# A change to a kernel

A Trainium2 kernel in Tile. Each change is traced through the code before it is run; then its result is given, and at the end why.

## The kernel

This version passes the check below.

~~~python
from contextlib import ExitStack
import numpy as np
import concourse.bass as bass
import concourse.tile as tile
from concourse import mybir
from concourse.masks import make_identity
F32 = mybir.dt.float32
F16 = mybir.dt.float16
BF = mybir.dt.bfloat16
U32 = mybir.dt.uint32
AF = mybir.ActivationFunctionType
ALU = mybir.AluOpType
AX = mybir.AxisListType
PSUM = bass.MemoryType.PSUM
DRAM = bass.MemoryType.DRAM
P = 128
NT = 2048
TC = 4
CW = 512
E = 8
CAP = 640
NSC = 9216
def body(tc, A, out, dbg=None):
    nc = tc.nc
    act, dve, pool, pe = nc.scalar, nc.vector, nc.gpsimd, nc.tensor
    def opn(name, **kw):
        es = ExitStack()
        return es, es.enter_context(tc.tile_pool(name=name, bufs=1, reuse_waits="tile", **kw))
    s_cp, cp = opn("cp", side="left")
    s_wp, wp = opn("wp", side="left")
    s_dp = ExitStack()
    dp = s_dp.enter_context(tc.tile_pool(name="dp", bufs=1, space=DRAM))
    s_pt, pt = opn("pt", space=PSUM)
    s_ps, pss = opn("pss", space=PSUM)
    s_b0, lb0 = opn("lb0", side="left")
    s_b1, lb1 = opn("lb1", side="left")
    lb = (lb0, lb1)
    s_a1, la1 = opn("la1", side="right")
    s_a2, la2 = opn("la2", side="right")
    def dump(name, ap):
        if dbg is not None and name in dbg:
            nc.sync.dma_start(dbg[name], ap)
    PT = [pt, 3]
    def psum(name, shape=(P, CW), dt=F32):
        return PT[0].tile(list(shape), dt, tag="t", name=name, bufs=PT[1])
    def mm3(ps, terms, start=True, stop=True):
        n = len(terms)
        for i, (wh, wl, ah, al) in enumerate(terms):
            pe.matmul(ps, lhsT=wh, rhs=ah, start=start and i == 0, stop=False)
            pe.matmul(ps, lhsT=wl, rhs=ah, start=False, stop=False)
        for i, (wh, wl, ah, al) in enumerate(terms):
            pe.matmul(ps, lhsT=wh, rhs=al, start=False, stop=stop and i == n - 1)
    def raw_tile(name):
        return wp.tile([P, 1024], F32, tag="raw", name=name, bufs=4)
    def pair_tile(p, tag, name, bufs):
        return p.tile([P, 2, 2, CW], F16, tag=tag, name=name, bufs=bufs)
    def split_w(hi, lo, src, scale, eng=None):
        if eng is pool:
            pool.tensor_scalar_mul(src, src, scale)
            act.copy(hi, src)
            pool.tensor_tensor(lo, src, hi, ALU.subtract)
            return
        act.activation(hi, src, AF.Copy, scale=scale)
        dve.scalar_tensor_tensor(lo, src, scale, hi, ALU.mult, ALU.subtract)
    def split_ps(dst, m, ps, bias=None, scale=1.0, cols=slice(0, CW)):
        hi, lo = dst[:, m, 0, cols], dst[:, m, 1, cols]
        if bias is not None:
            act.activation(hi, ps, AF.Identity, bias=bias)
            dve.scalar_tensor_tensor(lo, ps, bias, hi, ALU.add, ALU.subtract)
        else:
            act.activation(hi, ps, AF.Copy, scale=scale)
            dve.scalar_tensor_tensor(lo, ps, scale, hi, ALU.mult, ALU.subtract)
    def split_sb(dst, m, src, eng=None, cols=slice(0, CW)):
        act.copy(dst[:, m, 0, cols], src)
        (eng or dve).tensor_tensor(dst[:, m, 1, cols], src, dst[:, m, 0, cols], ALU.subtract)
    fl = lambda a: a.rearrange("p k o -> p (k o)")
    condbc = cp.tile([P, 2, E], F32, name="condbc")
    nc.sync.dma_start(fl(condbc), A["cond"].rearrange("b g -> (b g)").partition_broadcast(P))
    xres = []
    for t in range(TC):
        x_t = cp.tile([P, 2, CW], F32, name=f"xres{t}")
        xres.append(x_t)
    wraw = []
    for g2 in range(4):
        r = raw_tile(f"wc{g2}")
        for i in range(2):
            nc.sync.dma_start(
                r[:, i * 512:(i + 1) * 512], A["wc"][:, g2 * 1024 + i * 512:g2 * 1024 + (i + 1) * 512])
        wraw.append(r)
    qr0 = la1.tile([P, 1024], F32, tag="pf", name="qr0", bufs=2)
    qr1 = la1.tile([P, 1024], F32, tag="pf", name="qr1", bufs=2)
    nc.sync.dma_start(qr0[:, 0:512], A["wqkvm"][:, 0:512])
    for m in range(2):
        nc.sync.dma_start(xres[0][:, m], A["xT"][:, m, 0:CW])
    pb = cp.tile([P, 18], F32, name="pb")
    nc.sync.dma_start(pb, A["pb"])
    nc.sync.dma_start(qr0[:, 512:1024], A["wqkvm"][:, 512:1024])
    nc.sync.dma_start(qr1, A["wqkvm"][:, 1024:2048])
    rope = la2.tile([P, 3, 8, 32], F32, name="rope")
    nc.sync.dma_start(rope.rearrange("p a t i -> p (a t i)"), A["rope"])
    for t in range(1, TC):
        nc.sync.dma_start(xres[t], A["xT"][:, :, t * CW:(t + 1) * CW])
    ident = cp.tile([P, P], F32, name="ident")
    make_identity(nc, ident)
    identb = cp.tile([P, P], BF, name="identb")
    pool.tensor_copy(identb, ident)
    cmask = cp.tile([P, P], BF, name="cmask")
    pool.memset(cmask, 0.0)
    pool.affine_select(out=cmask, in_=cmask, pattern=[[-1, P]], compare_op=ALU.is_ge,
                       fill=-1e30, base=0, channel_multiplier=1)
    tri = cp.tile([P, P], BF, name="tri")
    pool.memset(tri, 1.0)
    pool.affine_select(out=tri, in_=tri, pattern=[[1, P]], compare_op=ALU.is_gt,
                       fill=0.0, base=0, channel_multiplier=-1)
    c64 = cp.tile([64, P], F16, name="c64")
    pool.memset(c64, 64.0)
    onesb = cp.tile([P, P], BF, name="onesb")
    pool.memset(onesb, 1.0)
    zero = cp.tile([P, 256], F16, name="zero")
    pool.memset(zero, 0.0)
    xe = dp.tile([NSC, 512], F16, name="xe")
    eo = dp.tile([E * CAP, 256], F32, name="eo")
    zrow = xe[0:E * CAP].rearrange("(e p n) (g f) -> e p (n g) f", e=E, p=P, g=2)
    def zero_init(e):
        nc.sync.dma_start(zrow[e], zero.unsqueeze(1).to_broadcast([P, 2 * CAP // P, 256]))
    wb = []
    wt0 = la1.tile([P, 1024], F32, tag="ph", name="wt0", bufs=3)
    wt1 = la1.tile([P, 1024], F32, tag="ph", name="wt1", bufs=3)
    def w_bot(b):
        h = la2.tile([P, 2, 256], F16, name=f"wbh{b}")
        l = la2.tile([P, 2, 256], F16, name=f"wbl{b}")
        for k in range(2):
            acc = wt0[:, b * 512 + k * 256:b * 512 + (k + 1) * 256]
            for g in range(E):
                src = wraw[g // 2][:, (g % 2) * 512 + k * 256:(g % 2) * 512 + (k + 1) * 256]
                y = condbc[:, b, g:g + 1]
                if b == 0 and (k == 0 or g > 4):
                    if g == 0:
                        dve.tensor_scalar(acc, src, y, None, ALU.mult)
                    else:
                        dve.scalar_tensor_tensor(acc, src, y, acc, ALU.mult, ALU.add)
                elif g == 0:
                    act.activation(acc, src, AF.Copy, scale=y)
                else:
                    tmp = wt1[:, (g % 4) * 256:(g % 4 + 1) * 256]
                    act.activation(tmp, src, AF.Copy, scale=y)
                    pool.tensor_tensor(acc, acc, tmp, ALU.add)
        for k in range(2):
            acc = wt0[:, b * 512 + k * 256:b * 512 + (k + 1) * 256]
            dve.scalar_tensor_tensor(acc, acc, 32.0, qr0[:, k * 256:(k + 1) * 256], ALU.mult, ALU.mult)
            act.copy(h[:, k], acc)
            dve.tensor_tensor(l[:, k], acc, h[:, k], ALU.subtract)
        wb.append((h, l))
    w_bot(0)
    bs = cp.tile([P, 18], F32, name="bs")
    act.mul(bs[:, 0:2], pb[:, 0:2], 32.0)
    act.mul(bs[:, 2:4], pb[:, 2:4], 0.5)
    act.mul(bs[:, 6:8], pb[:, 6:8], 64.0)
    wqh = la2.tile([P, 2, 768], F16, name="wqh")
    wql = la2.tile([P, 2, 768], F16, name="wql")
    split_w(wqh[:, 0, 0:512], wql[:, 0, 0:512], qr0[:, 512:1024], 16.0)
    split_w(wqh[:, 0, 512:768], wql[:, 0, 512:768], qr1[:, 0:256], 16.0)
    split_w(wqh[:, 1], wql[:, 1], qr1[:, 256:1024], 16.0)
    QK, VS, OS, PO, MX, LT = {}, {}, {}, {}, {}, [None]
    x1s = [None] * TC
    SQ = (0,3)
    LQ = []
    def qkv(t):
        b, j = t // 2, t % 2
        if j == 0:
            QK[b] = la1.tile([P, 4, 2, 1024], F16, tag="qk", name=f"qk{b}", bufs=2)
            VS[b] = la1.tile([P, 8, 2, 256], F16, tag="vs", name=f"vs{b}", bufs=2)
        xs = pair_tile(la2, "x0", f"x0s{t}", 1)
        for m in range(2):
            split_sb(xs, m, xres[t][:, m], dve if t == 0 else pool)
        hs = pair_tile(la2, "hs", f"hs{t}", 2)
        for mo in range(2):
            ps = psum(f"pc{t}{mo}")
            osl = slice(mo * P, (mo + 1) * P)
            h, l = wb[b]
            mm3(ps, [(h[:, k, osl], l[:, k, osl], xs[:, k, 0], xs[:, k, 1]) for k in range(2)])
            split_ps(hs, mo, ps, bias=bs[:, mo:mo + 1])
        dump(f"hs{t}", hs)
        vs = VS[b]
        for tb in range(4):
            kc = 4 * j + tb
            tsl = slice(tb * P, (tb + 1) * P)
            hp_ = [(hs[:, k, 0, tsl], hs[:, k, 1, tsl]) for k in range(2)]
            big = pss.tile([P, 1024], F32, tag="s", name=f"pa{t}{tb}", bufs=2) if t in SQ and tb % 2 else None
            ps = psum(f"pq{t}{tb}") if big is None else big[:, 0:CW]
            mm3(ps, [(*hp_[k], wqh[:, k, 0:512], wql[:, k, 0:512]) for k in range(2)])
            pv = ps.rearrange("p (h d) -> p h d", h=4)
            pr = pv[:, :, 0:64].rearrange("p h (e i) -> p h e i", e=2)
            ra = la2.tile([P, 4, 2, 32], F32, tag="ra", name="ra", bufs=2)
            rb = la2.tile([P, 4, 2, 32], F32, tag="rb", name="rb", bufs=2)
            cs_ = rope[:, 0, kc].unsqueeze(1).unsqueeze(1).to_broadcast([P, 4, 2, 32])
            sn_ = rope[:, 1:3, kc].unsqueeze(1).to_broadcast([P, 4, 2, 32])
            dve.tensor_tensor(ra, pr, cs_, ALU.mult)
            dve.tensor_tensor(rb, pr[:, :, ::-1, :], sn_, ALU.mult)
            lp_ = pool.tensor_tensor(ra, ra, rb, ALU.add)
            qh = la2.tile([P, 4, 2, P], F16, tag="qh", name="qh", bufs=2)
            rv = ra.rearrange("p h e i -> p h (e i)")
            act.copy(qh[:, :, 0, 0:64], rv)
            pool.tensor_tensor(qh[:, :, 1, 0:64], rv, qh[:, :, 0, 0:64], ALU.subtract)
            act.activation(qh[:, :, 0, 64:128], pv[:, :, 64:128], AF.Copy, scale=1.0 / 64)
            dve.scalar_tensor_tensor(qh[:, :, 1, 64:128], pv[:, :, 64:128], 1.0 / 64, qh[:, :, 0, 64:128], ALU.mult, ALU.subtract)
            tr = nc.sync.dma_start_transpose(QK[b].rearrange("p a l t -> p (a l) t")[:, :, kc * P:(kc + 1) * P],
                                        qh.rearrange("p h l d -> p (h l d)"))
            LT[0] = tr = tr.ins
            if t < 2:
                with tc.issue_after(tr):
                    zero_init(4 * t + tb)
            ps = psum(f"pv{t}{tb}", (P, 256)) if big is None else big[:, CW:CW + 256]
            mm3(ps, [(*hp_[k], wqh[:, k, 512:768], wql[:, k, 512:768]) for k in range(2)])
            LQ[:] = [lp_.ins, act.activation(vs[:, kc, 0], ps, AF.Copy, scale=1.0 / 64).ins]
            dve.scalar_tensor_tensor(vs[:, kc, 1], ps, 1.0 / 64, vs[:, kc, 0], ALU.mult, ALU.subtract)
    SC = 1.0 / (64.0 * 128.0)
    LN256 = 5.545177444479562
    def att_scores(b, qt, heads):
        nk = (qt + 1) * P
        nh = len(heads)
        qsl = slice(qt * P, (qt + 1) * P)
        s = pss.tile([P, 1024], F32, tag="s", name=f"s{b}{qt}{heads[0]}", bufs=2)
        for i, hd in enumerate(heads):
            qs, ks = QK[b][:, hd], QK[b][:, 2 + hd]
            for c0 in range(0, nk, CW):
                c1 = min(nk, c0 + CW)
                last = c1 == nk
                o = s[:, i * CW + c0:i * CW + c1]
                pe.matmul(o, lhsT=qs[:, 0, qsl], rhs=ks[:, 0, c0:c1], start=True, stop=False)
                pe.matmul(o, lhsT=qs[:, 0, qsl], rhs=ks[:, 1, c0:c1], start=False, stop=False)
                pe.matmul(o, lhsT=qs[:, 1, qsl], rhs=ks[:, 0, c0:c1], start=False, stop=not last)
                if last:
                    pe.matmul(s[:, i * CW + nk - P:i * CW + nk], lhsT=identb, rhs=cmask, start=False, stop=True)
        if heads[0] == 0:
            MX[b, qt] = la1.tile([P, 4, 2], F32, tag="mx", name=f"mx{b}{qt}", bufs=4)
        mx = MX[b, qt]
        h0 = heads[0]
        if nh == 2:
            dve.tensor_reduce(mx[:, 0], s.rearrange("p (h n) -> p h n", h=2)[:, :, 0:nk], AX.X, ALU.max)
        else:
            dve.tensor_reduce(mx[:, 0, h0:h0 + 1], s[:, 0:nk], AX.X, ALU.max)
        dve.tensor_scalar(mx[:, 1, h0:h0 + nh], mx[:, 0, h0:h0 + nh], -SC, LN256, ALU.mult, ALU.add)
        pf = la1.tile([P, 1024], F32, tag="pf", name="pf", bufs=2)
        ph = la1.tile([P, 2048], F16, tag="ph", name="ph", bufs=3)
        phv = ph[:, 0:nh * 2 * nk].rearrange("p (h l n) -> p h l n", h=nh, l=2)
        pfv = pf[:, 0:nh * nk].rearrange("p (h n) -> p h n", h=nh)
        for i, hd in enumerate(heads):
            act.activation(pfv[:, i], s[:, i * CW:i * CW + nk], AF.Exp, bias=mx[:, 1, hd:hd + 1], scale=SC,
                           accum_out=mx[:, 2, hd:hd + 1])
        act.copy(phv[:, :, 0], pfv)
        half = 0 if nh * nk < 512 else (nk * 5 // 8 // 32 * 32 if nh == 1 else nk // 2)
        if half:
            dve.tensor_tensor(phv[:, :, 1, 0:half], pfv[:, :, 0:half], phv[:, :, 0, 0:half], ALU.subtract)
        pool.tensor_tensor(phv[:, :, 1, half:nk], pfv[:, :, half:nk], phv[:, :, 0, half:nk], ALU.subtract)
        pT = la1.tile([P, 16, P], F16, tag="pT", name="pT", bufs=3)
        nc.sync.dma_start_transpose(pT[:, 0:nh * 2 * (qt + 1)], ph[:, 0:nh * 2 * nk])
        return pT
    def att_out(b, qt, heads, pT):
        vs = VS[b]
        if (b, qt // 4) not in OS:
            OS[b, qt // 4] = pair_tile(la1, "os", f"os{b}{qt // 4}", 2)
        if heads[0] == 0:
            PO[b, qt] = pss.tile([P, 2, P], F32, tag="o", name=f"po{b}{qt}", bufs=1)
        po = PO[b, qt]
        n = qt + 1
        for i, hd in enumerate(heads):
            vsl = slice(hd * P, (hd + 1) * P)
            o = i * 2 * n
            mm3(po[:, hd], [(pT[:, o + kc], pT[:, o + n + kc], vs[:, kc, 0, vsl], vs[:, kc, 1, vsl]) for kc in range(n)])
        if heads[-1] == 1:
            mx = MX[b, qt]
            dve.reciprocal(mx[:, 3], mx[:, 2])
            on = la1.tile([P, 2, P], F32, tag="on", name=f"on{b}{qt}", bufs=1)
            oq = la1.tile([P, 2, 2, P], F16, tag="oq", name=f"oq{b}{qt}", bufs=2)
            dve.tensor_tensor(on, po, mx[:, 3].unsqueeze(2).to_broadcast([P, 2, P]), ALU.mult)
            act.copy(oq[:, :, 0], on)
            dve.tensor_tensor(oq[:, :, 1], on, oq[:, :, 0], ALU.subtract)
            dst = OS[b, qt // 4].rearrange("p h l q -> p (h l) q")[:, :, (qt % 4) * P:(qt % 4 + 1) * P]
            nc.sync.dma_start_transpose(dst, oq.rearrange("p h l q -> p (h l q)"))
    def att_proj(b, j, cols):
        t = 2 * b + j
        os_ = OS[b, j]
        if x1s[t] is None:
            x1s[t] = pair_tile(lb[b], "x1", f"x1s{t}", 2)
        for mo in range(2):
            ps = pss.tile([P, CW], F32, tag="o", name=f"pw{t}{mo}{cols.start}", bufs=1)[:, cols]
            osl = slice(mo * P, (mo + 1) * P)
            mm3(ps, [(woh[:, k, osl], wol[:, k, osl], os_[:, k, 0, cols], os_[:, k, 1, cols]) for k in range(2)])
            xr = xres[t][:, mo, cols]
            dve.scalar_tensor_tensor(xr, ps, 1.0 / 128, xr, ALU.mult, ALU.add)
            split_sb(x1s[t], mo, xr, cols=cols)
        if cols.stop == CW:
            dump(f"x1_{t}", xres[t])
    def attention(b, order, lag=2):
        seq = []
        for qt in order:
            seq += [(qt, (0, 1))] if qt < 4 else [(qt, (0,)), (qt, (1,))]
        pts = {}
        for i in range(len(seq) + lag):
            if i < len(seq):
                pts[i] = att_scores(b, *seq[i])
            if i >= lag:
                qt, heads = seq[i - lag]
                att_out(b, qt, heads, pts.pop(i - lag))
                if heads[-1] == 1:
                    j, r4 = qt // 4, qt % 4
                    if (b, j) == (1, 1):
                        if r4 % 2:
                            att_proj(b, j, slice((r4 - 1) * P, (r4 + 1) * P))
                    elif r4 == 3:
                        att_proj(b, j, slice(0, CW))
    qkv(0)
    lq0 = LQ[:]
    w_bot(1)
    qkv(1)
    r = raw_tile("rwo")
    woh = la1.tile([P, 2, 256], F16, name="woh")
    wol = la1.tile([P, 2, 256], F16, name="wol")
    with tc.issue_after(LT[0]):
        nc.sync.dma_start(r[:, 0:512], A["wo"])
    split_w(fl(woh), fl(wol), r[:, 0:512], 16.0)
    lt1 = LT[0]
    attention(0, range(8))
    qkv(2)
    qkv(3)
    s_a2.close()
    s_c2, hp = opn("hp", side="left")
    WgT = cp.tile([P, 2, E], F32, name="WgT")
    nc.sync.dma_start(WgT, A["WgT"])
    iota8 = cp.tile([P, E], F32, name="iota8")
    nc.sync.dma_start(iota8, A["iota8"].partition_broadcast(P))
    trash = cp.tile([P, 2, 16], F32, name="trash")
    nc.sync.dma_start(trash, A["trash"])
    gidx = cp.tile([P, 2, 16], U32, name="gidx")
    gates = cp.tile([P, 2, 16], F32, name="gates")
    cum = cp.tile([P, 17, E], BF, name="cum")
    dve.memset(cum[:, 0], 0.0)
    scat = []
    c2w = {}
    CE = (dve,pool)
    def c2_weights(b):
        lp = lb[b]
        r = nc.sync.value_load(cix[0:1, b, 0:1], min_val=0, max_val=7)
        bpk = lp.tile([P, 266], F32, name=f"bpk{b}")
        nc.sync.dma_start(bpk, A["bpk"][bass.ds(r, 1)].rearrange("o p f -> p (o f)"))
        wsp = lp.tile([P, 4096], F16, name=f"c2w{b}")
        wdn_hi = lp.tile([P, 4, 264], F16, name=f"wdnh{b}")
        wdn_lo = lp.tile([P, 4, 264], F16, name=f"wdnl{b}")
        for c in range(4):
            rw = raw_tile(f"c2r{b}{c}")
            nc.sync.dma_start(rw, A["c2"][bass.ds(r, 1), :, c * 1024:(c + 1) * 1024].rearrange("o p f -> p (o f)"))
            if c < 2:
                split_w(wsp[:, c * 2048:c * 2048 + 1024], wsp[:, c * 2048 + 1024:(c + 1) * 2048], rw, 64.0, CE[b])
            elif c == 2:
                split_w(wdn_hi[:, :, 0:256], wdn_lo[:, :, 0:256], rw.rearrange("p (k o) -> p k o", k=4), 64.0, CE[b])
            else:
                pm = psum(f"pm{b}", (P, 4, E))
                for hc in range(4):
                    for k in range(2):
                        pe.matmul(pm[:, hc], lhsT=rw[:, k * 512 + hc * P:k * 512 + (hc + 1) * P], rhs=WgT[:, k],
                                  start=k == 0, stop=k == 1)
                split_w(wdn_hi[:, :, 256:264], wdn_lo[:, :, 256:264], pm, 64.0)
        bdx = raw_tile(f"bdx{b}")
        brow = bdx[:, 512:776]
        dve.tensor_scalar_mul(brow[:, 0:256], bpk[:, 10:266], 64.0)
        bdk = bdx[:, 0:256].rearrange("p (k m) -> p k m", k=2)
        dve.tensor_copy(bdk, bpk[:, 8:10].unsqueeze(2).to_broadcast([P, 2, P]))
        pl = psum(f"pl{b}", (P, E))
        for k in range(2):
            pe.matmul(pl, lhsT=bdk[:, k], rhs=WgT[:, k], start=k == 0, stop=k == 1)
        dve.tensor_scalar_mul(brow[:, 256:264], pl, 64.0)
        bw = lp.tile([64, 264], F16, name=f"bw{b}")
        dve.memset(bw, 0.0)
        act.copy(bw[0:1], brow[0:1])
        act.copy(bw[32:33], brow[32:33])
        dve.tensor_tensor(bw[32:33], brow[32:33], bw[32:33], ALU.subtract)
        bx = lp.tile([P, 12], F32, name=f"bx{b}")
        dve.tensor_scalar_mul(bx[:, 0:8], bpk[:, 0:8], 64.0)
        dve.tensor_scalar_mul(bx[:, 8:12], bpk[:, 0:4], 0.5)
        c2w[b] = (wsp, wdn_hi, wdn_lo, bw, bx)
    def route(t, b0, nb, zt, lg, ps):
        jb = 4 * t + b0
        jsl = slice(jb, jb + nb)
        rp = (hp, hp, cp)[t] if t < 3 else lw
        lm = rp.tile([P, nb, E], F32, tag=f"lm{max(t, 1)}", name=f"lm{jb}", bufs=2)
        li = hp.tile([P, nb, E], U32, tag="li", name="li", bufs=2)
        for i in range(nb):
            dve.max(lm[:, i], lg[b0 + i])
            dve.max_index(li[:, i], lm[:, i], lg[b0 + i])
        lf = rp.tile([P, 2, nb], F32, tag=f"lf{max(t, 1)}", name=f"lf{jb}", bufs=2)
        dve.tensor_copy(lf, li[:, :, 0:2].rearrange("p t k -> p k t"))
        oh = hp.tile([P, 2, nb, E], F32, tag="oh", name="oh", bufs=2)
        dve.tensor_tensor(oh, iota8.unsqueeze(1).unsqueeze(1).to_broadcast([P, 2, nb, E]),
                          lf.unsqueeze(3).to_broadcast([P, 2, nb, E]), ALU.is_equal)
        sel = hp.tile([P, nb, E], BF, tag="sel", name="sel", bufs=2)
        dve.tensor_tensor(sel, oh[:, 0], oh[:, 1], ALU.add)
        pp = ps[:, 264:264 + nb * E].rearrange("p (t e) -> p t e", e=E)
        pe.matmul(pp, lhsT=onesb, rhs=cum[:, jb].unsqueeze(1).to_broadcast([P, nb, E]), start=True, stop=False)
        pe.matmul(pp, lhsT=tri, rhs=sel, start=False, stop=nb == 1)
        for i in range(nb - 1):
            pe.matmul(pp[:, i + 1:nb], lhsT=onesb, rhs=sel[:, i].unsqueeze(1).to_broadcast([P, nb - 1 - i, E]),
                      start=False, stop=i == nb - 2)
        for i in range(nb):
            dve.tensor_tensor(cum[:, jb + i + 1], cum[:, jb + i], sel[:, i], ALU.add)
        base = hp.tile([P, 2, nb], F32, tag="base", name="base", bufs=2)
        dve.tensor_scalar_mul(base, lf, float(CAP))
        dve.tensor_tensor(oh, oh, pp.unsqueeze(1).to_broadcast([P, 2, nb, E]), ALU.mult)
        pos = rp.tile([P, 2, nb], F32, tag=f"pos{max(t, 1)}", name=f"pos{jb}", bufs=2)
        dve.tensor_reduce(pos, oh, AX.X, ALU.add)
        ia = hp.tile([P, 2, nb], F32, tag="ia", name="ia", bufs=2)
        ib = hp.tile([P, 2, nb], F32, tag="ib", name="ib", bufs=2)
        dve.scalar_tensor_tensor(ib, pos, float(CAP) - 0.5, trash[:, :, jsl], ALU.is_gt, ALU.mult)
        dve.scalar_tensor_tensor(ia, pos, float(CAP), base, ALU.min, ALU.add)
        sidx = rp.tile([P, 2, nb], U32, tag=f"sidx{max(t, 1)}", name=f"sidx{jb}", bufs=2)
        RT[:] = [dve.tensor_tensor(sidx, ia, ib, ALU.max).ins]
        for i in range(nb):
            for k in range(2):
                ins = pool.indirect_dma_start(out=xe, out_offset=bass.IndirectOffsetOnAxis(ap=sidx[:, k, i:i + 1], axis=0),
                                              in_=zt[b0 + i].rearrange("p a d -> p (a d)"), in_offset=None)
                for q in scat:
                    tc.declare_no_dep(ins.ins, q.ins, reason="disjoint rows")
                scat.append(ins)
        def rest():
            rq = hp if t < 2 else lw
            keep = rq.tile([P, 2, nb], F32, tag=f"keep{t // 2}", name="keep", bufs=2)
            dve.tensor_scalar(keep, pos, float(CAP) - 0.5, None, ALU.is_lt)
            dve.tensor_scalar(pos, pos, float(CAP - 1), None, ALU.min)
            gi = rq.tile([P, 2, nb], F32, tag=f"gi{t // 2}", name="gi", bufs=2)
            dve.tensor_scalar(gi, lf, -384.0, 3584.0, ALU.mult, ALU.add)
            dve.scalar_tensor_tensor(gi, pos, 511.5, gi, ALU.is_gt, ALU.mult)
            dve.scalar_tensor_tensor(pos, lf, 512.0, pos, ALU.mult, ALU.add)
            dve.tensor_tensor(gidx[:, :, jsl], gi, pos, ALU.add)
            gd = rq.tile([P, 2, nb], F32, tag=f"gd{t // 2}", name="gd", bufs=2)
            dve.tensor_tensor(gd[:, 1], lm[:, :, 1], lm[:, :, 0], ALU.subtract)
            act.activation(gd[:, 1], gd[:, 1], AF.Exp, scale=1.0 / 4096)
            dve.tensor_scalar_add(gd[:, 0], gd[:, 1], 1.0)
            dve.reciprocal(gd[:, 0], gd[:, 0])
            dve.tensor_tensor(gd[:, 1], gd[:, 1], gd[:, 0], ALU.mult)
            dve.tensor_tensor(gates[:, :, jsl], gd, keep, ALU.mult)
        return rest
    mw = {}
    mx3 = []
    def moe_weights(e):
        if e % 6 < 2:
            if not mx3:
                mx3.extend(lw.tile([P, 2, 2, 1024], F16, tag=f"ex0{i}", name=f"mx{i}") for i in range(3))
            w2 = mx3[2 * (e % 6)]
            chunks = [w2[:, 0], w2[:, 1], mx3[1][:, e % 6]]
        else:
            wsp = mp.tile([P, 3, 2, 1024], F16, tag="ws", name=f"mw{e}", bufs=4)
            chunks = [wsp[:, c] for c in range(3)]
        mw[e] = chunks
        raws = []
        def load(c):
            rw = raw_tile(f"mr{e}{c}")
            nc.sync.dma_start(rw, A["moe"][e, :, c * 1024:(c + 1) * 1024])
            raws.append(rw)
        def split(c):
            split_w(chunks[c][:, 0], chunks[c][:, 1], raws[c], 64.0)
        for c in range(3):
            load(c)
        return split
    cmx = cp.tile([P, 2, E], F32, name="cmx")
    cix = cp.tile([P, 2, E], U32, name="cix")
    rwx = cp.tile([P, 2, E], F32, name="rwx")
    rsum = cp.tile([P, 2, 1], F32, name="rsum")
    rmx = cp.tile([P, 2, E], F32, name="rmx")
    rix = cp.tile([P, 2, E], U32, name="rix")
    wsum = cp.tile([P, 2, 1], F32, name="wsum")
    we = cp.tile([P, 2, 2], F32, name="we")
    wex = cp.tile([P, 2, 2], F32, name="wex")
    for b in range(2):
        dve.max(cmx[:, b], condbc[:, b])
        dve.max_index(cix[:, b], cmx[:, b], condbc[:, b])
    dve.tensor_tensor(rwx, condbc, cmx[:, :, 0:1].to_broadcast([P, 2, E]), ALU.subtract)
    act.activation(rwx, rwx, AF.Exp)
    dve.tensor_reduce(rsum, rwx, AX.X, ALU.add)
    dve.reciprocal(rsum, rsum)
    dve.tensor_tensor(rwx, rwx, rsum.to_broadcast([P, 2, E]), ALU.mult)
    for b in range(2):
        dve.max(rmx[:, b], rwx[:, b])
        dve.max_index(rix[:, b], rmx[:, b], rwx[:, b])
    dve.tensor_reduce(wsum, rmx[:, :, 0:2], AX.X, ALU.add)
    dve.reciprocal(wsum, wsum)
    dve.tensor_tensor(we, rmx[:, :, 0:2], wsum.to_broadcast([P, 2, 2]), ALU.mult)
    dve.tensor_scalar_mul(wex, we, 1.0 / 12.0)
    dve.scalar_tensor_tensor(we, we, 1.0 - 1.0 / 12.0, wex, ALU.mult, ALU.add)
    dve.tensor_scalar_mul(we, we, 64.0)
    hids, PZ, RT, ZA = {}, [None], [], []
    def c2_up(t, cols=slice(0, CW)):
        wsp, _, _, _, bx = c2w[t // 2]
        n = cols.stop - cols.start
        if t not in hids:
            hids[t] = hp.tile([P, 4, 2, CW], F16, tag="hid", name=f"hid{t}", bufs=2)
        hid = hids[t]
        for hc in range(4):
            pu, pg = psum(f"pu{t}{hc}", (P, n)), psum(f"pg{t}{hc}", (P, n))
            for ps, base in ((pu, 0), (pg, 2048)):
                mm3(ps, [(wsp[:, base + k * 512 + hc * P:base + k * 512 + (hc + 1) * P],
                          wsp[:, base + 1024 + k * 512 + hc * P:base + 1024 + k * 512 + (hc + 1) * P],
                          x1s[t][:, k, 0, cols], x1s[t][:, k, 1, cols]) for k in range(2)])
            th = hp.tile([P, CW], F32, tag="silu", name="silu", bufs=2)[:, 0:n]
            us = hp.tile([P, CW], F32, tag="us", name="us", bufs=2)[:, 0:n]
            act.activation(th, pu, AF.Tanh, bias=bx[:, 8 + hc:9 + hc], scale=1.0 / 128)
            act.activation(us, pu, AF.Identity, bias=bx[:, hc:hc + 1])
            dve.scalar_tensor_tensor(th, th, 1.0, us, ALU.add, ALU.mult)
            dve.scalar_tensor_tensor(th, pg, bx[:, 4 + hc:5 + hc], th, ALU.add, ALU.mult)
            act.activation(hid[:, hc, 0, cols], th, AF.Copy, scale=1.0 / 128)
            dve.scalar_tensor_tensor(hid[:, hc, 1, cols], th, 1.0 / 128, hid[:, hc, 0, cols], ALU.mult, ALU.subtract)
    def c2_down(t, blocks):
        _, wdn_hi, wdn_lo, bw, _ = c2w[t // 2]
        hid = hids[t]
        if blocks[0] == 0:
            hids[t, "z"] = ({}, {})
        zt, lg = hids[t, "z"]
        nb = 1 if t < 2 else 2
        zp = hp if t < 3 else PZ[0]
        for tb in blocks[::2]:
            z = zp.tile([P, 2, 2, 256], F16, tag="zt", name=f"zt{t}{tb}", bufs=3)
            if t < 2:
                pss_ = [psum(f"pz{t}{tb + i}").unsqueeze(1) for i in range(2)]
            else:
                pss_ = [pss.tile([P, 2, CW], F32, tag="s", name=f"pz{t}{tb}", bufs=2)]
            for j, ps in enumerate(pss_):
                for i in range(nb):
                    tsl = slice((tb + j + i) * P, (tb + j + i + 1) * P)
                    pe.matmul(ps[:, i, 0:264], lhsT=c64, rhs=bw, start=True, stop=False)
                    mm3(ps[:, i, 0:264], [(hid[:, hc, 0, tsl], hid[:, hc, 1, tsl], wdn_hi[:, hc], wdn_lo[:, hc])
                                          for hc in range(4)], start=False)
                js = slice(j, j + nb)
                ZA[:] = [act.activation(z[:, js, 0], ps[:, :, 0:256], AF.Copy, scale=1.0 / 64).ins]
                dve.scalar_tensor_tensor(z[:, js, 1], ps[:, :, 0:256], 1.0 / 64, z[:, js, 0], ALU.mult, ALU.subtract)
                for i in range(nb):
                    zt[tb + j + i] = z[:, j + i]
                    lg[tb + j + i] = ps[:, i, 256:264]
        def go():
            with tc.high_priority():
                return route(t, blocks[0], len(blocks), zt, lg, ps[:, nb - 1])
        return go
    with tc.issue_after(lt1):
        c2_weights(0)
    attention(1, range(8))
    c2_up(0)
    c2_up(1)
    with tc.issue_after(LT[0]):
        c2_weights(1)
    c2_down(0, [0, 1, 2, 3])()()
    c2_down(1, [0, 1, 2, 3])()()
    c2_up(2)
    rests = [c2_down(2, [0, 1])(), c2_down(2, [2, 3])()]
    s_a1.close()
    s_zp, PZ[0] = opn("zp", side="left")
    s_lw, lw = opn("lw", side="right")
    s_xb, xb = opn("xb", side="right")
    split0 = moe_weights(0)
    lor = raw_tile("lor")
    nc.sync.dma_start(lor, A["lora"])
    c2_up(3, slice(0, 256))
    c2_up(3, slice(256, 512))
    rests.append(c2_down(3, [0, 1])())
    rests.append(c2_down(3, [2, 3])())
    with tc.issue_after(RT[0]), tc.issue_after(ZA[0]):
        for c in range(3):
            split0(c)
    s_ps.close()
    s_pt.close()
    s_pt, pt = opn("pt2", space=PSUM)
    PT[:] = [pt, 4]
    s_pa, pa = opn("pa", space=PSUM)
    s_zp.close()
    s_c2.close()
    s_b1.close()
    s_b0.close()
    def load_mlp(name, src, dscale, pl_, tag):
        ws = []
        for hf in range(3):
            w = pl_.tile([P, 2, 2, 1024], F16, tag=f"{tag}{hf}", name=f"{name}{hf}")
            ws.append(w)
            def go(hf=hf, w=w):
                for c in range(2):
                    rw = raw_tile(f"{name}r{hf}{c}")
                    nc.sync.dma_start(rw, src((2 * hf + c) * 1024))
                    sc_ = 64.0 if (hf < 2 or dscale is None) else dscale
                    split_w(w[:, c, 0], w[:, c, 1], rw, sc_)
            yield go
        return ws
    def start_mlp(*a):
        g = load_mlp(*a)
        gos = []
        while True:
            try:
                gos.append(next(g))
            except StopIteration as st:
                return st.value, gos
    def load_ex(b, k):
        r = nc.sync.value_load(rix[0:1, b, k:k + 1], min_val=0, max_val=7)
        return start_mlp(f"ex{b}{k}", lambda o: A["l1"][bass.ds(r, 1), :, o:o + 1024].rearrange("o p f -> p (o f)"),
                         we[:, b, k:k + 1], lw if k == 0 else gp, f"ex{k}")
    shared, todo = start_mlp("sh", lambda o: A["shw"][:, o:o + 1024], None, lw, "sh")
    wgc = {}
    weff = []
    tern = []
    def prep_gru():
        for nm in ("mWg", "mWc"):
            rw = raw_tile("r" + nm)
            nc.sync.dma_start(rw[:, 0:512], A[nm])
            h = lw.tile([P, 2, 256], F16, name=nm + "h")
            l = lw.tile([P, 2, 256], F16, name=nm + "l")
            split_w(fl(h), fl(l), rw[:, 0:512], 16.0)
            wgc[nm] = (h, l)
    def prep_lora():
        wrow = lw.tile([P, 2], F32, name="wrow")
        nc.sync.dma_start(wrow, A["condr"])
        for b in range(2):
            bw = lw.tile([P, 256], F32, tag="bw", name=f"bw{b}")
            dve.tensor_scalar(bw, lor[:, 256:512], wrow[:, b:b + 1], 2.0, ALU.mult, ALU.mult)
            ps = psum(f"plo{b}", (P, 2, 256))
            for k in range(2):
                pe.matmul(ps[:, k], lhsT=lor[:, k * P:(k + 1) * P], rhs=bw, start=True, stop=True)
            wf = raw_tile(f"wf{b}")
            dve.tensor_tensor(wf[:, 0:512], lor[:, 512:1024], fl(ps), ALU.add)
            h = lw.tile([P, 2, 256], F16, name=f"weh{b}")
            l = lw.tile([P, 2, 256], F16, name=f"wel{b}")
            split_w(fl(h), fl(l), wf[:, 0:512], 64.0)
            weff.append((h, l))
    ones = lw.tile([P, P], F32, name="ones")
    pool.memset(ones, 1.0)
    tst = {}
    def tern_sum(i):
        nm = ("fW1", "fW2")[i]
        tw = lw.tile([P, 2048], F16, name="t" + nm)
        st = lw.tile([P, 8], F32, name=f"st{i}")
        rws = []
        tst[i] = (tw, st, rws)
        for c in range(2):
            rw = raw_tile(f"rt{i}{c}")
            nc.sync.dma_start(rw, A[nm][:, c * 1024:(c + 1) * 1024])
            dve.tensor_reduce(st[:, c:c + 1], rw, AX.X, ALU.add, apply_absolute_value=True)
            rws.append(rw)
        dve.tensor_tensor(st[:, 2:3], st[:, 0:1], st[:, 1:2], ALU.add)
    def tern_round(i):
        tw, st, rws = tst[i]
        ps = psum(f"pst{i}", (P, 1))
        pe.matmul(ps, lhsT=ones, rhs=st[:, 2:3], start=True, stop=True)
        dve.tensor_scalar(st[:, 3:4], ps, 1.0 / 262144, 1e-8, ALU.mult, ALU.max)
        dve.tensor_scalar_mul(st[:, 4:5], st[:, 3:4], 0.5)
        dve.tensor_scalar_mul(st[:, 5:6], st[:, 3:4], -0.5)
        for c in range(2):
            tsl = slice(c * 1024, (c + 1) * 1024)
            dve.tensor_scalar(tw[:, tsl], rws[c], st[:, 5:6], None, ALU.is_lt)
            dve.scalar_tensor_tensor(tw[:, tsl], rws[c], st[:, 4:5], tw[:, tsl], ALU.is_gt, ALU.subtract)
        tern.append(tw)
    with tc.issue_after(RT[0]):
        prep_lora()
    todo = rests + todo[:2] + [prep_gru] + todo[2:] + [lambda: tern_sum(0), lambda: tern_round(0), lambda: tern_sum(1), lambda: tern_round(1)]
    s_mo, mp = opn("mo", side="left")
    NL = 5
    def moe_load(e, s0, n, tag):
        xt = mp.tile([P, 4, n], F16, tag="xt" + tag, name=f"xt{e}{tag}", bufs=2)
        rows = xe[e * CAP + s0:e * CAP + s0 + n]
        nc.sync.dma_start_transpose(xt, rows)
        return xt
    LD, LG = [], []
    def moe_run(e, xt, s0, n, tag, extra=None, mid=None):
        wsp = mw[e]
        hh = mp.tile([P, 4, 2, n], F16, tag="hh" + tag, name=f"hh{e}{tag}", bufs=2)
        for hc in range(4):
            pi, pg = psum(f"mi{e}{tag}{hc}", (P, n)), psum(f"mg{e}{tag}{hc}", (P, n))
            for ps, off in ((pi, hc * P), (pg, 512 + hc * P)):
                mm3(ps, [(wsp[k][:, 0, off:off + P], wsp[k][:, 1, off:off + P],
                          xt[:, k], xt[:, 2 + k]) for k in range(2)])
            g = mp.tile([P, n], F32, tag="mgel", name="mgel", bufs=3)
            ia_ = act.activation(g, pi, AF.Gelu, scale=1.0 / 4096)
            id_ = dve.tensor_tensor(g, g, pg, ALU.mult)
            LG[:] = [act.copy(hh[:, hc, 0], g).ins]
            LD[:] = [(pool if tag == "a" else dve).tensor_tensor(hh[:, hc, 1], g, hh[:, hc, 0], ALU.subtract).ins]
            if extra is not None and hc < 3:
                with tc.issue_after(ia_.ins), tc.issue_after(id_.ins):
                    extra(hc)
        if mid is not None:
            mid(0)
        for s5 in range(n // P):
            ps = pa.tile([P, 256], F32, tag="acc", name=f"me{e}{tag}{s5}", bufs=4)
            ssl = slice(s5 * P, (s5 + 1) * P)
            mm3(ps, [(hh[:, hc, 0, ssl], hh[:, hc, 1, ssl],
                      wsp[2][:, 0, hc * 256:(hc + 1) * 256],
                      wsp[2][:, 1, hc * 256:(hc + 1) * 256]) for hc in range(4)])
            eb = xb.tile([P, 256], F32, tag="eb", name=f"eb{e}{tag}{s5}", bufs=3)
            act.activation(eb, ps, AF.Copy, scale=2.0 ** -18)
            r0 = e * CW + s5 * P if tag == "a" else E * CW + e * P
            nc.sync.dma_start(eo[r0:r0 + P], eb)
    split1 = moe_weights(1)
    for c in range(3):
        split1(c)
    for e in range(E):
        sp = moe_weights(e + 2) if e + 2 < E else None
        if 0 < e < E - 2:
            for c in range(3):
                sp(c)
        xa = moe_load(e, 0, CW, "a")
        moe_run(e, xa, 0, CW, "a", sp if e == 0 else None)
        if e < E - NL:
            xb_ = moe_load(e, CW, P, "b")
            moe_run(e, xb_, CW, P, "b")
        if e == 0:
            with tc.issue_after(RT[0]), tc.issue_after(ZA[0]):
                for _ in range(4):
                    todo.pop(0)()
            dump("gates", gates)
            dump("gidx", gidx)
        else:
            for _ in range(2 if e < 4 else 1):
                if todo:
                    todo.pop(0)()
    x2s = {}
    cts = {}
    def gather(t):
        for tb in range(4):
            jb = 4 * t + tb
            gt = xb.tile([P, 2, 256], F32, tag="gt", name=f"gt{jb}", bufs=4)
            for k in range(2):
                pool.indirect_dma_start(out=gt[:, k], out_offset=None, in_=eo[0:E * CW] if t == 0 else eo,
                                        in_offset=bass.IndirectOffsetOnAxis(ap=gidx[:, k, jb:jb + 1], axis=0))
            cts[jb] = gt
    def weigh(jb):
        gt = cts[jb]
        dve.tensor_scalar(gt[:, 0], gt[:, 0], gates[:, 0, jb:jb + 1], None, ALU.mult)
        dve.scalar_tensor_tensor(gt[:, 0], gt[:, 1], gates[:, 1, jb:jb + 1], gt[:, 0], ALU.mult, ALU.add)
    def combine(t):
        xs = pair_tile(xb, "x2", f"x2s{t}", 2)
        for tb in range(4):
            jb = 4 * t + tb
            ct = cts.pop(jb)[:, 0]
            ps = psum(f"pt{jb}", (P, 2, P))
            for m in range(2):
                pe.transpose(ps[:, m], ct[:, m * P:(m + 1) * P], ident)
            bsl = slice(tb * P, (tb + 1) * P)
            dve.tensor_tensor(xres[t][:, :, bsl], xres[t][:, :, bsl], ps, ALU.add)
        for m in range(2):
            split_sb(xs, m, xres[t][:, m])
        x2s[t] = xs
        dump(f"x2_{t}", xres[t])
    for i, e in enumerate(range(E - NL, E)):
        if i == 1:
            gather(0)
        xb_ = moe_load(e, CW, P, "b")
        moe_run(e, xb_, CW, P, "b", mid=combine if i == NL - 1 else None)
        if NL - 3 <= i < NL - 1:
            with tc.issue_after(LD[0]):
                for jb in range(2):
                    weigh(2 * (i - NL + 3) + jb)
    with tc.issue_after(LG[0]):
        act.preload_act_table(AF.Gelu_apprx_tanh)
    while todo:
        todo.pop(0)()
    s_mo.close()
    s_gp, gp = opn("gp", side="left")
    LAG = 2
    def l1_steps(t, mlps):
        xs = x2s[t]
        st = {}
        seq = [(mi, hc) for mi in range(3) for hc in range(8)]
        def up(i):
            if i == 0:
                st["acc"] = [pa.tile([P, CW], F32, tag="acc", name=f"ac{t}{mo}", bufs=4) for mo in range(2)]
            mi, hc = seq[i]
            w = mlps[mi]
            fsl = slice(hc * P, (hc + 1) * P)
            pg, pu = psum(f"lg{t}{mi}{hc}"), psum(f"lu{t}{mi}{hc}")
            for ps, wi in ((pg, 0), (pu, 1)):
                mm3(ps, [(w[wi][:, k, 0, fsl], w[wi][:, k, 1, fsl], xs[:, k, 0], xs[:, k, 1]) for k in range(2)])
            g = gp.tile([P, CW], F32, tag="lgel", name="lgel", bufs=3)
            ia_ = act.activation(g, pg, AF.Gelu_apprx_tanh, scale=1.0 / 64)
            id_ = dve.tensor_tensor(g, g, pu, ALU.mult)
            GL[:] = [ia_.ins, id_.ins]
            hl = gp.tile([P, 2, CW], F16, tag="lhl", name="lhl", bufs=4)
            act.copy(hl[:, 0], g)
            dve.tensor_tensor(hl[:, 1], g, hl[:, 0], ALU.subtract)
            st[i] = hl
        def down(i):
            mi, hc = seq[i]
            w = mlps[mi][2]
            hl = st.pop(i)
            dsl = [slice((hc % 4) * 256 + mo * P, (hc % 4) * 256 + (mo + 1) * P) for mo in range(2)]
            n = len(seq)
            for mo in range(2):
                pe.matmul(st["acc"][mo], lhsT=w[:, hc // 4, 0, dsl[mo]], rhs=hl[:, 0], start=i == 0, stop=False)
                pe.matmul(st["acc"][mo], lhsT=w[:, hc // 4, 1, dsl[mo]], rhs=hl[:, 0], start=False, stop=False)
            for mo in range(2):
                pe.matmul(st["acc"][mo], lhsT=w[:, hc // 4, 0, dsl[mo]], rhs=hl[:, 1], start=False, stop=i == n - 1)
        def step(i):
            if i < len(seq):
                up(i)
            if i >= LAG:
                down(i - LAG)
        return [lambda i=i: step(i) for i in range(len(seq) + LAG)], st
    last = {}
    GL = []
    def gru(t, accs):
        cs = pair_tile(gp, "act", f"cs{t}", 5)
        for mo in range(2):
            split_ps(cs, mo, accs[mo], scale=1.0 / 64)
        dump(f"cs{t}", cs)
        x3 = pair_tile(gp, "act", f"x3s{t}", 5)
        lc = gp.tile([P, 2], F32, tag="lc", name=f"lc{t}", bufs=2)
        for mo in range(2):
            osl = slice(mo * P, (mo + 1) * P)
            pg, pc = psum(f"gg{t}{mo}"), psum(f"gc{t}{mo}")
            for ps, nm in ((pg, "mWg"), (pc, "mWc")):
                wh, wl = wgc[nm]
                mm3(ps, [(wh[:, k, osl], wl[:, k, osl], cs[:, k, 0], cs[:, k, 1]) for k in range(2)])
            ga = gp.tile([P, CW], F32, tag="ga", name="ga", bufs=2)
            ca = gp.tile([P, CW], F32, tag="ca", name="ca", bufs=2)
            act.activation(ga, pg, AF.Tanh, bias=bs[:, 2 + mo:3 + mo], scale=1.0 / 2048)
            act.activation(ca, pc, AF.Tanh, bias=pb[:, 4 + mo:5 + mo], scale=1.0 / 1024)
            dve.tensor_scalar(ga, ga, 0.5, 0.5, ALU.mult, ALU.add)
            init = 0.0 if t % 2 == 0 else last[t - 1][:, mo:mo + 1]
            hn = gp.tile([P, CW], F32, tag="hn", name="hn", bufs=2)
            dve.tensor_tensor_scan(hn, ga, ca, init, ALU.mult, ALU.add)
            if t % 2 == 0:
                dve.tensor_copy(lc[:, mo:mo + 1], hn[:, CW - 1:CW])
            dve.tensor_tensor(xres[t][:, mo], xres[t][:, mo], hn, ALU.add)
            split_sb(x3, mo, xres[t][:, mo])
        last[t] = lc
        dump(f"x3_{t}", xres[t])
        return x3
    def lora(t, x3):
        ys = pair_tile(gp, "act", f"ys{t}", 5)
        wh, wl = weff[t // 2]
        for mo in range(2):
            osl = slice(mo * P, (mo + 1) * P)
            ps = psum(f"py{t}{mo}")
            mm3(ps, [(wh[:, k, osl], wl[:, k, osl], x3[:, k, 0], x3[:, k, 1]) for k in range(2)])
            split_ps(ys, mo, ps, bias=bs[:, 6 + mo:7 + mo])
        dump(f"ys{t}", ys)
        return ys
    def ffn_steps(t, ys):
        tw1, tw2 = tern
        st = {}
        def step(i):
            if i == 0:
                st["acc"] = [pa.tile([P, CW], F32, tag="acc", name=f"af{t}{mo}", bufs=4) for mo in range(2)]
            accs = st["acc"]
            if i < 8:
                fc = i
                ps = psum(f"pf{t}{fc}")
                for hl_ in range(2):
                    for k in range(2):
                        pe.matmul(ps, lhsT=tw1[:, k * 1024 + fc * P:k * 1024 + (fc + 1) * P], rhs=ys[:, k, hl_],
                                  start=k == 0 and hl_ == 0, stop=k == 1 and hl_ == 1)
                g = gp.tile([P, CW], F32, tag="lgel", name="fgel", bufs=3)
                act.activation(g, ps, AF.Gelu, bias=pb[:, 8 + fc:9 + fc], scale=1.0 / 64)
                hl = gp.tile([P, 2, CW], F16, tag="lhl", name="fhl", bufs=4)
                act.copy(hl[:, 0], g)
                dve.tensor_tensor(hl[:, 1], g, hl[:, 0], ALU.subtract)
                st[fc] = hl
            if i >= LAG:
                fc = i - LAG
                hl = st.pop(fc)
                tail = t == TC - 1 and i == 7 + LAG
                for hl_, mo in ((0, 0), (1, 0), (0, 1), (1, 1)) if tail else ((0, 0), (0, 1), (1, 0), (1, 1)):
                    pe.matmul(accs[mo], lhsT=tw2[:, fc * 256 + mo * P:fc * 256 + (mo + 1) * P], rhs=hl[:, hl_],
                              start=fc == 0 and hl_ == 0, stop=fc == 7 and hl_ == 1)
            if i == 7 + LAG:
                for mo in range(2):
                    ot = gp.tile([P, CW], F32, tag="ot", name="ot", bufs=2)
                    n = 256 if tail and mo else CW
                    for c in range(0, CW, n):
                        dve.scalar_tensor_tensor(ot[:, c:c + n], accs[mo][:, c:c + n], pb[:, 16 + mo:17 + mo],
                                                 xres[t][:, mo, c:c + n], ALU.add, ALU.add)
                        nc.sync.dma_start(out[:, mo, t * CW + c:t * CW + c + n], ot[:, c:c + n])
        return [lambda i=i: step(i) for i in range(8 + LAG)]
    prev = None
    mlps = None
    for t in range(TC):
        b = t // 2
        if t % 2 == 0:
            e0, gos = load_ex(b, 0)
            if t > 0:
                for go in gos:
                    go()
                gos = []
            e1, gos1 = load_ex(b, 1)
            gos = gos + gos1
            mlps = [shared, e0, e1]
        steps, st = l1_steps(t, mlps)
        fsteps = None
        for i, s_ in enumerate(steps):
            s_()
            if t % 2 == 0 and gos and i in ((1, 2, 4, 6, 8, 11) if t == 0 else (3, 5, 8)):
                with tc.issue_after(GL[0]), tc.issue_after(GL[1]):
                    gos.pop(0)()
            if i == 2 and t < TC - 1:
                gather(t + 1)
                for jb in range(4):
                    weigh(4 * (t + 1) + jb)
            if prev is not None:
                if i == 1:
                    x3 = gru(prev[0], prev[1]["acc"])
                elif i == 4:
                    ys = lora(prev[0], x3)
                elif i == 7:
                    fsteps = ffn_steps(prev[0], ys)
                    if t < TC - 1:
                        for f_ in fsteps:
                            f_()
            if i == 14 and t < TC - 1:
                combine(t + 1)
        prev = (t, st)
    x3 = gru(prev[0], prev[1]["acc"])
    for f_ in fsteps[:6]:
        f_()
    ys = lora(prev[0], x3)
    for f_ in fsteps[6:] + ffn_steps(prev[0], ys):
        f_()
    for s_ in (s_gp, s_xb, s_lw, s_pa, s_pt, s_dp, s_wp, s_cp):
        s_.close()
def layout(inp):
    f = lambda n: np.asarray(inp[n])
    c = np.ascontiguousarray
    A = {}
    def kmaj(w, k):
        return w.reshape(k, P, -1).transpose(1, 0, 2).reshape(P, -1)
    A["xT"] = c(f("x").reshape(NT, 2, P).transpose(2, 1, 0))
    A["cond"] = c(f("cond_8"))
    A["condr"] = c(np.repeat(f("cond_8").T, 16, axis=0))
    A["wc"] = c(f("L0_cond_weight").reshape(E, 256, 2, P).transpose(3, 0, 2, 1).reshape(P, -1))
    mask = f("L0_cond_mask").reshape(256, 2, P).transpose(2, 1, 0).reshape(P, 512)
    wqkv = [f("L0_attn_" + n).transpose(1, 0, 2).reshape(2, P, 256) for n in ("wq", "wk", "wv")]
    wqkv = np.concatenate(wqkv, axis=2).transpose(1, 0, 2).reshape(P, 1536)
    A["wqkvm"] = c(np.concatenate([mask, wqkv], axis=1))
    A["wo"] = c(kmaj(f("L0_attn_wo"), 2))
    ang = np.power(np.float32(10000.0), -np.arange(32, dtype=np.int32) / np.float32(32)).astype(np.float32)
    rad = (np.arange(1024, dtype=np.float32)[:, None] * ang[None, :]).astype(np.float32)
    cos, sin = np.cos(rad).astype(np.float32), np.sin(rad).astype(np.float32)
    tab = np.stack([cos, -sin, sin]) / np.float32(64)
    A["rope"] = c(tab.reshape(3, 8, P, 32).transpose(2, 0, 1, 3).reshape(P, -1))
    def km(w, k):
        e = w.shape[0]
        return w.reshape(e, k, P, -1).transpose(0, 2, 1, 3).reshape(e, P, -1)
    up, gt, dn = f("L0_cond2_W_up"), f("L0_cond2_W_gate"), f("L0_cond2_W_down")
    A["c2"] = c(np.concatenate([km(up.transpose(0, 2, 1), 2), km(gt.transpose(0, 2, 1), 2),
                                km(dn.transpose(0, 2, 1), 4), km(dn, 2)], axis=2))
    bu, bg, bd = f("L0_cond2_b_up"), f("L0_cond2_b_gate"), f("L0_cond2_b_down")
    A["bpk"] = c(np.concatenate([bu.reshape(E, 4, P).transpose(0, 2, 1), bg.reshape(E, 4, P).transpose(0, 2, 1),
                                 bd.reshape(E, 2, P).transpose(0, 2, 1),
                                 np.broadcast_to(bd[:, None, :], (E, P, 256))], axis=2))
    A["WgT"] = c(f("L0_ffn_Wg").T.reshape(2, P, E).transpose(1, 0, 2))
    A["moe"] = c(np.concatenate([km(f("L0_ffn_W1"), 2), km(f("L0_ffn_W2"), 4)], axis=2))
    A["iota8"] = np.arange(8, dtype=np.float32)
    tok = np.arange(16)[None, :] * P + np.arange(P)[:, None]
    A["trash"] = c(np.stack([E * CAP + tok, E * CAP + NT + tok], axis=1).astype(np.float32))
    A["l1"] = c(np.concatenate([km(f("L1_cond_skill_gate"), 2), km(f("L1_cond_skill_up"), 2),
                                km(f("L1_cond_skill_down"), 8)], axis=2))
    A["shw"] = c(np.concatenate([kmaj(f("L1_cond_shared_gate"), 2), kmaj(f("L1_cond_shared_up"), 2),
                                 kmaj(f("L1_cond_shared_down"), 8)], axis=1))
    A["mWg"] = c(kmaj(f("L1_attn_Wg").T, 2))
    A["mWc"] = c(kmaj(f("L1_attn_Wc").T, 2))
    As, Bs = f("L1_cond2_As"), f("L1_cond2_Bs")
    A["lora"] = c(np.concatenate([As.reshape(P, 256), Bs.transpose(0, 2, 1).reshape(P, 256),
                                  kmaj(f("L1_cond2_W_base").T, 2)], axis=1))
    A["fW1"] = c(kmaj(f("L1_ffn_W1").T, 2))
    A["fW2"] = c(kmaj(f("L1_ffn_W2").T, 8))
    pp = lambda n, k: f(n).reshape(k, P).T
    A["pb"] = c(np.concatenate([pp("L0_cond_bias", 2), pp("L1_attn_bg", 2), pp("L1_attn_bc", 2),
                                pp("L1_cond2_b_base", 2), pp("L1_ffn_b1", 8), pp("L1_ffn_b2", 2)], axis=1))
    return A
def kernel(**inputs):
    import concourse.bacc as bacc
    from concourse.bass_utils import run_bass_kernel_spmd
    arrays = layout(inputs)
    nc = bacc.Bacc("TRN2", target_bir_lowering=False, num_devices=1)
    A = {k: nc.dram_tensor(k, v.shape, mybir.dt.from_np(v.dtype), kind="ExternalInput").ap() for k, v in arrays.items()}
    out = nc.dram_tensor("out", (P, 2, NT), F32, kind="ExternalOutput").ap()
    with tile.TileContext(nc, schedule_with_timeline_sim=True) as tc:
        body(tc, A, out)
    r = run_bass_kernel_spmd(nc, [arrays], core_ids=[0])
    o = np.asarray(r.results[0]["out"])
    return np.ascontiguousarray(o.transpose(2, 1, 0).reshape(2, 1024, 256))
~~~

## The check

Each version is built for the chip and then run in the instruction-level simulator with its race detector on. The run must end, and the outputs must be finite and agree with the reference within bounds. A version can fail by a data race, a semaphore race, a deadlock, NaN or inf, wrong values, a read of memory that it has not written, or a refusal by the build. The simulator fills memory that was never written with NaN and refuses most reads of bytes that still belong to an earlier tile. Tile gives a tile its slot at its first write; tiles of one tag take their slots in the order in which the code first writes them, while other ready work may be reordered; a deadlock over slots is found when the kernel is built. The race detector takes semaphore waits and drains, with what follows from them, as order. Queue order serves between TensorE's matmuls and transposes, except in the row-tile case below; on another engine it does not order a compute instruction's write after an earlier compute instruction's read, whatever the distance. It also counts as data races, when nothing orders them, two engines on one PSUM bank and 32-partition quadrant, reads included; two matmuls from different row tiles of one tiling mode into one bank and quadrant; and two Pool instructions in which different Q7 cores both read or both write the same 16 partitions, the cores being counted from each operand's start partition. A wait on an engine's compute instruction covers its earlier compute instructions. Most reads of SBUF or PSUM bytes last written under another tensor's name are refused, padding included.

## Change 1, to the kernel above

~~~diff
--- before.py
+++ after.py
@@ -383,12 +383,12 @@
         jb = 4 * t + b0
         jsl = slice(jb, jb + nb)
         rp = (hp, hp, cp)[t] if t < 3 else lw
-        lm = rp.tile([P, nb, E], F32, tag=f"lm{max(t, 1)}", name=f"lm{jb}", bufs=2)
+        lm = rp.tile([P, nb, E], F32, tag=f"lm{max(t, 1)}", name=f"lm{jb}", bufs=3)
         li = hp.tile([P, nb, E], U32, tag="li", name="li", bufs=2)
         for i in range(nb):
             dve.max(lm[:, i], lg[b0 + i])
             dve.max_index(li[:, i], lm[:, i], lg[b0 + i])
-        lf = rp.tile([P, 2, nb], F32, tag=f"lf{max(t, 1)}", name=f"lf{jb}", bufs=2)
+        lf = rp.tile([P, 2, nb], F32, tag=f"lf{max(t, 1)}", name=f"lf{jb}", bufs=3)
         dve.tensor_copy(lf, li[:, :, 0:2].rearrange("p t k -> p k t"))
         oh = hp.tile([P, 2, nb, E], F32, tag="oh", name="oh", bufs=2)
         dve.tensor_tensor(oh, iota8.unsqueeze(1).unsqueeze(1).to_broadcast([P, 2, nb, E]),
@@ -406,7 +406,7 @@
         base = hp.tile([P, 2, nb], F32, tag="base", name="base", bufs=2)
         dve.tensor_scalar_mul(base, lf, float(CAP))
         dve.tensor_tensor(oh, oh, pp.unsqueeze(1).to_broadcast([P, 2, nb, E]), ALU.mult)
-        pos = rp.tile([P, 2, nb], F32, tag=f"pos{max(t, 1)}", name=f"pos{jb}", bufs=2)
+        pos = rp.tile([P, 2, nb], F32, tag=f"pos{max(t, 1)}", name=f"pos{jb}", bufs=3)
         dve.tensor_reduce(pos, oh, AX.X, ALU.add)
         ia = hp.tile([P, 2, nb], F32, tag="ia", name="ia", bufs=2)
         ib = hp.tile([P, 2, nb], F32, tag="ib", name="ib", bufs=2)
@@ -514,14 +514,14 @@
         if blocks[0] == 0:
             hids[t, "z"] = ({}, {})
         zt, lg = hids[t, "z"]
-        nb = 1 if t < 2 else 2
+        nb = 1 if t < 2 else len(blocks)
         zp = hp if t < 3 else PZ[0]
         for tb in blocks[::2]:
             z = zp.tile([P, 2, 2, 256], F16, tag="zt", name=f"zt{t}{tb}", bufs=3)
             if t < 2:
                 pss_ = [psum(f"pz{t}{tb + i}").unsqueeze(1) for i in range(2)]
             else:
-                pss_ = [pss.tile([P, 2, CW], F32, tag="s", name=f"pz{t}{tb}", bufs=2)]
+                pss_ = [pss.tile([P, 2, CW], F32, tag="s", name=f"pz{t}{tb}", bufs=2)[:, 0:nb]]
             for j, ps in enumerate(pss_):
                 for i in range(nb):
                     tsl = slice((tb + j + i) * P, (tb + j + i + 1) * P)
@@ -559,7 +559,8 @@
     c2_up(3, slice(0, 256))
     c2_up(3, slice(256, 512))
     rests.append(c2_down(3, [0, 1])())
-    rests.append(c2_down(3, [2, 3])())
+    rests.append(c2_down(3, [2])())
+    rests.append(c2_down(3, [3])())
     with tc.issue_after(RT[0]), tc.issue_after(ZA[0]):
         for c in range(3):
             split0(c)
~~~

### Trace

1. The diff in order.
- `lm`, `lf` and `pos` in `route`: `bufs` goes from 2 to 3 under tags `lm1/2/3`, `lf1/2/3` and `pos1/2/3`. `sidx` keeps 2.
- `c2_down`: `nb` becomes `len(blocks)` for t >= 2, and the PSUM tile of tag `s` is viewed as `[:, 0:nb]`.
- The last call, on blocks [2, 3] of t=3, becomes two calls, [2] and [3]. `rests` gains one entry, which shifts `todo`.

2. Which calls see another `nb`? For t=0 and t=1 it stays 1. For t=2 with [0,1] and [2,3], and for t=3 with [0,1], the length is 2 and `[:, 0:2]` is the whole tile. Only [2] and [3] get `nb`=1.

3. Call [2]: `blocks[::2]` is [2], so one pass with tb=2. `ps` is [P,1,512], bank 0 of a two-bank tile. With j=0, i=0, `tsl` is 256:384, and `ps[:, 0, 0:264]` gets the bias matmul with `start=True` and then four hc terms. `js` is slice(0,1), and `z[:, 0:1, 0]` of [P,1,256] matches `ps[:, :, 0:256]`. Then `zt[2] = z[:, 0]` and `lg[2] = ps[:, 0, 256:264]`. Call [3] uses 384:512 and sets entry 3. `blocks[0]` is not 0, so `hids[3, "z"]` is kept. The half `z[:, 1]` and bank 1 are never written; no line reads them either, since scatter and route index only `b0 + 0`.

4. Can `route` with one block use a wrong bank or shape? `go` passes `ps[:, nb - 1]`, which is `ps[:, 0]`. `pp` is columns 264:272, viewed [P,1,8]. The `onesb` matmul starts the group and the `tri` matmul has `stop=nb == 1`, true; the loop `range(nb - 1)` is empty. This `start` clears has_written bits over the bank but, by the Trainium skill's PSUM page, not data, so logits in 256:264 survive. The z group is finished by then. ScalarE and VectorE reads of that bank against this TensorE write are same-bank accesses within one tile, which Tile serializes.

5. Are the positions the same? Block 14: `cum[:, 14]` through `onesb` plus the strict triangle of its `sel`. It then writes `cum[:, 15] = cum[:, 14] + sel`. Block 15 formerly had `cum[:, 14]` plus `sel[:, 0]` through `onesb`; now it reads `cum[:, 15]`. These are integers up to 16 per partition, exact in BF16, so the sums are equal. The last write is `cum[:, 16]`, inside 17. `trash` and `gidx` slices 14:15 and 15:16 are [P,2,1] and fit.

6. Slots at t=3: the routes have jb 12, 14 and 15. `lm3`, `lf3` and `pos3` are held until each `rest` runs, much later. Would the third tile wait for a `rest` that sits behind it? There are three tiles and three slots, so none waits. `sidx3` has 2: the third waits only for the scatters of jb=12, which depend on its own z. `li`, `oh`, `sel`, `base`, `ia` and `ib` have 2 and die within a route. `zt` in `PZ[0]` has 3 slots for zt30, zt32 and zt33. Tag `s` has 2: pz33 waits for pz30, read by z copies, `max`, `max_index` and `pp` only, while `rest` reads no PSUM. No cycle.

7. Scatters still number eight for t=3, each with a [P,1] index and a [P,512] row. The row view of `z[:, 0]` is contiguous. The `declare_no_dep` pairs concern rows given distinct positions, unchanged by step 5.

8. `RT[0]` and `ZA[0]` now name call [3]'s instructions. `split0` queues behind both, `prep_lora` behind `RT[0]`. Do these ancestors need a raw slot? Call [3] reads `hid`, `wdn_hi`, `wdn_lo` and `bw`, made earlier; none is behind `split0`. This closes.

9. `todo` now begins with five rests, while e=0 pops four. The new sequence is:
- e=1: rest of jb 15, sh0
- e=2: sh1, `prep_gru`
- e=3: sh2, `tern_sum(0)`
- e=4: `tern_round(0)`
- e=5: `tern_sum(1)`
- e=6: `tern_round(1)`

Thirteen entries against fourteen possible pops, so the list empties. The late rest writes `gidx[:, :, 15:16]` and `gates`; their first readers, `gather(3)` and the `weigh` calls after it, are traced far later, and even `gather(0)` comes after the e loop. `tern` order is still fW1, then fW2.

10. Does the shifted `tern_sum(0)` block the raw tag of 4? It holds rt00 and rt01 while e=4 calls `moe_weights(6)`, with mr60, mr61 and mr62. Two slots remain. If mr62 must wait for rt00, the release comes from `tern_round(0)`, which needs a `t` PSUM slot after `moe_run(4)`. That run uses `mw[4]`, split during e=2, so nothing depends on mr62. Alternatively mr60's split frees a slot: its target is `mx3[0]`, last read by expert 0, whose a and b runs are already traced. At e=5, mr70 to mr72 precede rt10 and rt11; `tern_round(1)` at e=6 has no raw load before it. No cycle over slots.

11. Do `keep1`, `gi1` and `gd1`, with 2 slots and five rests, hold? Each is used up inside its own rest, and the slot size is the maximum shape. Rests for t >= 2 touch `lw`, `cp` tiles, `gates` and `gidx`, not the closed `hp`.

12. Space in bytes per partition, padded to 32. Growth: `cp` 64+32+32 = 128, `hp` 128+32+32 = 192, `lw` 128. With `la2` open: `cp` 20608, `wp` 16384, lb pools 44608, `la1` 95360, `la2` 33792, total 210752. Against about 208 KiB that leaves about 2,100. With `hp` in place of `la2` (32640): 209600. With `zp` (6144), `lw` (67808) and `xb` (19456): 207648. With `mo` (86016): 36992 + 86016 + 87264 = 210272. All stay below.

13. New operand shapes with a unit dimension are ordinary VectorE access patterns; `lf.unsqueeze(3)` broadcasts to [P,2,1,8], matching `oh`. PSUM writes come from TensorE in F32, and no Pool instruction gains a PSUM operand.

14. Weighing: no fault was met. The riskiest new access is the third t=3 route, whose `lm`, `lf` and `pos` outlive it until e=1; `bufs=3` closes that, and the shifted `todo` still runs before any gather. The forecast is that the run ends with unchanged values, the leftover doubt being the SBUF margin of about 2 KiB.

Verdict before the run: it passes the check (chance of passing: 90 in 100).

### Result

The version passed the check.

## Why change 1 passed

A near version deadlocked:

~~~text
DeadlockException: Deadlock detected!
Tile lm15_3062 (needed by I-3064, InstMax from kernel.py::389) is waiting for a slot of tag 'lm3' of pool 'lw' (bufs=2); all of that tag's slots are held by lm12_2958, lm14_3015.
If the tiles on a line above must be live at the same time, raise bufs= for their tag or give some of them another tag.
  line 977, in kernel: with tile.TileContext(nc, schedule_with_timeline_sim=True) as tc:
~~~

From that version to this one:

~~~diff
--- before.py
+++ after.py
@@ -384,10 +384,10 @@
         jsl = slice(jb, jb + nb)
         rp = (hp, hp, cp)[t] if t < 3 else lw
-        lm = rp.tile([P, nb, E], F32, tag=f"lm{max(t, 1)}", name=f"lm{jb}", bufs=2)
+        lm = rp.tile([P, nb, E], F32, tag=f"lm{max(t, 1)}", name=f"lm{jb}", bufs=3)
         li = hp.tile([P, nb, E], U32, tag="li", name="li", bufs=2)
         for i in range(nb):
             dve.max(lm[:, i], lg[b0 + i])
             dve.max_index(li[:, i], lm[:, i], lg[b0 + i])
-        lf = rp.tile([P, 2, nb], F32, tag=f"lf{max(t, 1)}", name=f"lf{jb}", bufs=2)
+        lf = rp.tile([P, 2, nb], F32, tag=f"lf{max(t, 1)}", name=f"lf{jb}", bufs=3)
         dve.tensor_copy(lf, li[:, :, 0:2].rearrange("p t k -> p k t"))
         oh = hp.tile([P, 2, nb, E], F32, tag="oh", name="oh", bufs=2)
@@ -407,5 +407,5 @@
         dve.tensor_scalar_mul(base, lf, float(CAP))
         dve.tensor_tensor(oh, oh, pp.unsqueeze(1).to_broadcast([P, 2, nb, E]), ALU.mult)
-        pos = rp.tile([P, 2, nb], F32, tag=f"pos{max(t, 1)}", name=f"pos{jb}", bufs=2)
+        pos = rp.tile([P, 2, nb], F32, tag=f"pos{max(t, 1)}", name=f"pos{jb}", bufs=3)
         dve.tensor_reduce(pos, oh, AX.X, ALU.add)
         ia = hp.tile([P, 2, nb], F32, tag="ia", name="ia", bufs=2)
~~~

The most fragile place is the third `route` call for t=3. The changed calls `[0, 1]`, `[2]` and `[3]` write `lm12`, `lm14` and `lm15` under tag `lm3`, and each returned `rest` still reads its `lm`, `lf` and `pos`. The rests of 12 and 14 are popped at e == 0 inside `tc.issue_after(RT[0])`. `RT[0]` is by then the last route's `sidx` instruction, which descends from `lm15`.

With two slots this is a cycle: `lm15` needs a slot of `lm12` or `lm14`, their last reader is `gd[:, 1]` in `rest`, and that waits behind an instruction that needs `lm15`. The near version's message says exactly this: `lm15_3062` waits, and `lm12_2958` and `lm14_3015` hold both slots. `bufs=3` on `lm` removes the wait. `lf` and `pos` live as long, so two slots there would likely block in the same way (not run). `sidx` may keep 2, since no `rest` reads it.

The values hold as well. One-block calls use `ps[:, nb - 1]`, which is `ps[:, 0]`, and block 15 reads `cum[:, 15]`, to which `sel` of block 14 was added. The deciding rule, that a tile waits for a slot of its tag, comes from the message and the check; the cycle follows from the code.

On a chip. No chip run of this version is shown, and a pass in the simulator leaves that open.

The trace in hindsight. The forecast was right, and step 6 decided it: three `lm3`, `lf3` and `pos3` tiles, three slots. It did not trace that `tc.issue_after(RT[0])` at e == 0 would turn a two-slot wait into a cycle; the near version's message shows the deadlock. The counts were redone: 13 entries against 14 pops in step 9, and in step 12 a peak of 210752 bytes, about 2,100 under the limit of about 208 KiB. The result settles the SBUF margin left open in step 14 and the raw-slot doubt of step 10.

To carry over. When a routine that returns deferred work is called once more, count the tiles of each tag that the deferred part still reads, and check whether that part is ordered behind the newest call's instructions, which makes a missing slot a cycle.
